# A change to a kernel

A Trainium2 kernel in raw Bass. Each change is traced through the code before it is run; then its result is given, and at the end why.

## The inputs

From the reference program:

~~~python
kernel_name = 'mk_xattn_seq_d1_seqx_r2_4d67ff'
_drawn_inputs = setup_inputs
def setup_inputs(seed: int=0):
    np.random.seed(seed)
    _w = jnp.asarray
    def _rec_inputs():
        import jax
        import jax.numpy as jnp
        _rk = jax.random.key(seed)
        x = -0.0002928 + 1 * jax.random.normal(jax.random.fold_in(_rk, 1), (8, 224, 512), jnp.float32)
        _lenS = 224 - jax.random.randint(jax.random.fold_in(_rk, 7), (8,), 0, max(1, 224 // 4) + 1, jnp.int32)
        _lenS2 = 750 - jax.random.randint(jax.random.fold_in(_rk, 8), (8,), 0, max(1, 750 // 4) + 1, jnp.int32)
        _ctx_1024P = jax.random.normal(jax.random.fold_in(_rk, 11), (8, 16, 512), jnp.float32)
        _ctx_1024c = jax.random.dirichlet(jax.random.fold_in(_rk, 511), 0.3 * jnp.ones((16,), jnp.float32), (8, 750))
        _ctx_1024t = jnp.einsum('bsk,bkd->bsd', _ctx_1024c, _ctx_1024P)
        _ctx_1024t = _ctx_1024t * jax.lax.rsqrt(jnp.mean(jnp.square(_ctx_1024t)) + 1e-12) * 0.953939
        ctx_1024 = -1.39393e-06 + 0.999914 * (_ctx_1024t + 0.3 * jax.random.normal(jax.random.fold_in(_rk, 611), (8, 750, 512), jnp.float32))
        return (x, ctx_1024)
    x, ctx_1024 = _rec_inputs()
    def _L0_xattn_setup():
        import jax, jax.numpy as jnp
        import numpy as np
        D_MODEL = 512
        HEADS = 16
        D_K = D_MODEL // HEADS
        key = jax.random.key(seed)
        ks = jax.random.split(key, 12)
        B, S = (2, 1024)
        s = 1.0 / np.sqrt(D_MODEL)
        return {'queries': jax.random.normal(ks[0], (B, S, D_MODEL), jnp.float32), 'keys': jax.random.normal(ks[1], (B, S, D_MODEL), jnp.float32), 'values': jax.random.normal(ks[2], (B, S, D_MODEL), jnp.float32), 'Wq': jax.random.normal(ks[3], (D_MODEL, D_MODEL), jnp.float32) * s, 'bq': jnp.zeros((D_MODEL,), jnp.float32), 'Wk': jax.random.normal(ks[4], (D_MODEL, D_MODEL), jnp.float32) * s, 'bk': jnp.zeros((D_MODEL,), jnp.float32), 'Wv': jax.random.normal(ks[5], (D_MODEL, D_MODEL), jnp.float32) * s, 'bv': jnp.zeros((D_MODEL,), jnp.float32), 'Wo': jax.random.normal(ks[6], (D_MODEL, D_MODEL), jnp.float32) * s, 'bo': jnp.zeros((D_MODEL,), jnp.float32), 'gamma': jnp.ones((D_MODEL,), jnp.float32), 'beta': jnp.zeros((D_MODEL,), jnp.float32)}
    _L0_xattn_all = _L0_xattn_setup()
    _L0_xattn_in = {k: v for k, v in _L0_xattn_all.items() if k in ('Wq', 'bq', 'Wk', 'bk', 'Wv', 'bv', 'Wo', 'bo', 'gamma', 'beta')}
    del _L0_xattn_all
    return {'x': x, 'ctx_1024': ctx_1024, 'L0_xattn_Wq': _L0_xattn_in['Wq'], 'L0_xattn_bq': _L0_xattn_in['bq'], 'L0_xattn_Wk': _L0_xattn_in['Wk'], 'L0_xattn_bk': _L0_xattn_in['bk'], 'L0_xattn_Wv': _L0_xattn_in['Wv'], 'L0_xattn_bv': _L0_xattn_in['bv'], 'L0_xattn_Wo': _L0_xattn_in['Wo'], 'L0_xattn_bo': _L0_xattn_in['bo'], 'L0_xattn_gamma': _L0_xattn_in['gamma'], 'L0_xattn_beta': _L0_xattn_in['beta']}
def setup_inputs(seed=0):
    import zlib
    import numpy as np
    out = dict(_drawn_inputs(seed))
    spreads = {'L0_xattn_bq': (0.0, 0.422),
     'L0_xattn_bk': (0.0, 0.8),
     'L0_xattn_bv': (0.0, 0.1),
     'L0_xattn_bo': (0.0, 0.1),
     'L0_xattn_gamma': (1.0, 0.2),
     'L0_xattn_beta': (0.0, 0.1)}
    factors = {}
    for name, (base, spread) in spreads.items():
        noise = np.random.default_rng([zlib.crc32(name.encode()), seed]).standard_normal(out[name].shape)
        drawn = base * np.exp(spread * noise) if base else spread * noise
        out[name] = jnp.asarray(drawn.astype(out[name].dtype))
    for name, factor in factors.items():
        out[name] = (out[name] * factor).astype(out[name].dtype)
    return out
~~~

## The kernel

This version passes the check below. Parts that the changes do not touch are left out, as marked.

~~~python
from contextlib import ExitStack
import concourse.bass as bass
from concourse import mybir
F32 = mybir.dt.float32
F16 = mybir.dt.float16
ALU = mybir.AluOpType
ACT = mybir.ActivationFunctionType
AX = mybir.AxisListType
WSCALE = 16.0
DMA = 16
def build(nc, x, ctx_tokens, Wq, bq, Wk, bk, Wv, bv, Wo, bo, gamma, beta, out):
    B, NQ, D = x.shape
    NK = ctx_tokens.shape[1]
    HEADS = 16
    DK = D // HEADS
    P = 128
    DT = D // P
    QP = NQ // 2
    KT = 6
    KP = NK // KT
    KH = NK // 2
    HG = P // DK
    UNITS = HEADS // HG
    UNIT = 2 * HG
    STEPS = UNIT * UNITS
    LAST = B - 1
    SCORE_SCALE = 1.0 / (WSCALE * WSCALE * float(DK) ** 0.5)
    SPLIT_ROWS = ((0, 0), (1, 0), (0, 1))
    STACK_ROWS = DK * len(SPLIT_ROWS)
    STACK_DMAS = 4
    CT = -(-NK // P)
    CTX_TILES = [slice(P * i, min(P * i + P, NK)) for i in range(CT)]
    X_TILES = [slice(P * i, min(P * i + P, NQ)) for i in range(2)]
    ROW_BLOCK = 16
    NK_PAD = -(-NK // ROW_BLOCK) * ROW_BLOCK
    HALF_TILES = CT // 2
    BANK_COLS = 512
    RING = 2
    PIECES = 3 * HG
    EVEN = (((0, 0, 0),) * 2 + ((2, 0, 0),) * 6) * UNITS
    PIECES_IN = ((0, 0, 0), (0, 0, 0), (1, 1, 1), (1, 0, 0), (1, 1, 0), (1, 1, 1), (1, 0, 0), (1, 1, 0)) * UNITS
    AHEAD, INSIDE, BEHIND = range(3)
    WARM_UP = 8
    KEEP_UP = 4
    MAX_SCALE = 1024.0
    NU = B * UNITS
    VECTOR_HEADS = (HG * (NU - 1) - 2, HG * (NU - 1) - 1)
    assert QP * 2 == NQ and KP * KT == NK and UNITS % 2 == 0 and STACK_ROWS + HG <= P and KT == 6
    assert all(sum(sum(n) for n in PIECES_IN[i:i + UNIT]) == PIECES for i in range(0, STEPS, UNIT))
    VISIT = 1
    OWN = {0: ("K", 2, 1), 2: ("Q", 2), 4: ("K", 3, 1), 5: ("V", 3), 7: ("V", 4), 8: ("Q", 3), 10: ("V", 5)}
    NEXT = {12: ("K", 0, 0), 13: ("K", 1, 0), 15: ("V", 0), 16: ("V", 1), 21: ("K", 0, 1), 23: ("K", 1, 1), 24: ("Q", 0),
            26: ("Q", 1), 28: ("V", 2), 29: ("K", 2, 0), 31: ("K", 3, 0)}
    SPLIT = {1: (("ctxT", 0), ("ctxT", 1)), 2: (("ctxT", 2),), 9: (("ctxT", 3), ("ctxT", 4)), 10: (("ctxT", 5),),
             17: (("xT", 0), ("xT", 1))}
    SPLIT_ORDER = [t for s in sorted(SPLIT) for t in SPLIT[s]]
    SPLIT_SLOTS = 4
    FIRST_READERS = (("K", 0, 0), ("K", 0, 1), ("Q", 0))
    LAST_READERS = {("ctxT", 2): ("V", 3), ("ctxT", 3): ("V", 4), ("ctxT", 4): ("V", 5), ("ctxT", 5): ("V", 5),
                    ("xT", 0): ("Q", 3), ("xT", 1): ("Q", 3)}
    OUTPUT = {18: ("O", 0), 20: ("O", 1)}
    LATE = {12: ("V", 0), 13: ("V", 1), 15: ("V", 2)}
    TASK_BANKS = 2
    IN_BANKS = (0, 1, 2, 4, 5, 7)
    VISIT_BANK = IN_BANKS.index(VISIT) % TASK_BANKS
    EARLY = {s: t for s, t in NEXT.items() if t not in LATE.values()}
    EARLY_V = [t[1] for t in NEXT.values() if t[0] == "V"]
    assert all(s % UNIT in IN_BANKS and s % UNIT != VISIT for t in (OWN, NEXT, OUTPUT) for s in t) and len(IN_BANKS) % TASK_BANKS == 0
    assert not OWN.keys() & NEXT.keys() and not (OWN.keys() | NEXT.keys()) & OUTPUT.keys()
    O_STEPS = sorted(OUTPUT)
    SUMS_BEHIND = 2
    STAGES = {**{("attend", k): (2, VISIT) for k in range(KT)}, "sum_keys": (2, SUMS_BEHIND), "copy": (2, 3), ("invert", 0): (2, 4),
              ("invert", 1): (2, 4), "scale": (2, 5), "high": (2, 6), "low": (2, 7)}
    SPREAD = {**{("attend", k): (2, 2 + k) for k in range(KT)}, "sum_keys": (2, 7), "copy": (3, 0), ("invert", 0): (3, 1),
              ("invert", 1): (3, 2), "scale": (3, 3), "high": (3, 4), "low": (3, 5)}
    SPREAD_FROM = NU - UNITS
    TAIL = {NU - 3: {"copy": 0, ("invert", 0): 1, ("invert", 1): 2, "scale": 3, "high": 4, "low": 5},
            NU - 2: {**{("attend", k): max(k, 1) for k in range(KT)}, "sum_keys": 5, "copy": 6, ("invert", 0): 7, ("invert", 1): 8,
                     "scale": 9, "high": 10, "low": 10},
            NU - 1: {"copy": 11, ("invert", 0): 12, ("invert", 1): 13, "scale": 14, "high": 15, "low": 16}}
    HIGH_STEP, LOW_STEP = STAGES["high"][1], STAGES["low"][1]
    GAMMA_STEPS = (3 * UNIT + 2, 3 * UNIT + 5)
    SUM_STEPS = ((1, 4, 0), (1, 5, 1), (1, 7, 2), (2, 0, 3))
    assert UNIT + LOW_STEP < O_STEPS[0] and O_STEPS[1] < 2 * UNIT + HIGH_STEP
    STEP_OF = {t: s for s, t in {**OWN, **NEXT, **OUTPUT}.items()}
    SPLIT_KINDS = ("ctxT", "xT", "K", "Q", "W")
    prologue = [("W", "k", 0)] + [("ctxT", i) for i in range(3)] + [("xT", 0), ("xT", 1), ("W", "k", 1), ("W", "k", 2), ("K", 0, 0),
                ("K", 1, 0), ("W", "k", 3), ("ctxT", 3), ("ctxT", 4), ("ctxT", 5), ("K", 2, 0), ("W", "q", 0), ("W", "q", 1),
                ("K", 0, 1), ("Q", 0), ("W", "q", 2), ("W", "q", 3), ("K", 1, 1), ("W", "v", 0), ("W", "v", 1), ("Q", 1),
                ("W", "v", 2), ("W", "v", 3), ("K", 3, 0), ("W", "o", 0), ("V", 0), ("W", "o", 1), ("W", "o", 2), ("V", 1),
                ("W", "o", 3), ("V", 2)]
    PRO = len(prologue)
    PRO_BIASES = prologue.index(("K", 0, 0))
    def prologue_inputs(t):
        if t[0] not in "KQV":
            return []
        found = [("W", "v", f) for f in range(DT)] if t[0] == "V" else [("W", t[0].lower(), t[1])]
        return found + inputs_of(t)
    def tasks_of(b):
        known = isinstance(b, int)
        found = dict(OWN) if not known or b < B else {}
        found.update(NEXT if not known or b < LAST - 1 else EARLY if b == LAST - 1 else LATE if b == LAST else {})
        found.update(OUTPUT if not known or b > 0 else {})
        return found
    def is_last(u):
        return isinstance(u, int) and u == NU - 1
    def vector_sums(n):
        return isinstance(n, int) and n in VECTOR_HEADS
    def sums_on_gpsimd(n):
        return n - sum(i < n for i in VECTOR_HEADS) if isinstance(n, int) else n
    def has_next(b):
        return not isinstance(b, int) or b < LAST
    def for_next(b, s):
        return s in NEXT and has_next(b)
    def has_output(b):
        return OUTPUT.items() <= tasks_of(b).items()
    def iteration_tasks(b):
        found, splits = {}, 0
        for place, (s, t) in enumerate(sorted(tasks_of(b).items())):
            found[s] = (t, place, splits)
            splits += t[0] in SPLIT_KINDS
        return found
    def tasks_before(b):
        if isinstance(b, int):
            return PRO + sum(len(tasks_of(i)) for i in range(b))
        return PRO - len(OUTPUT) + (len(OWN) + len(NEXT) + len(OUTPUT)) * b
    def splits_before(b):
        return len([t for t in prologue if t[0] in SPLIT_KINDS]) + len([t for t in {**OWN, **NEXT}.values() if t[0] in SPLIT_KINDS]) * b
    def inputs_of(t):
        if t[0] == "Q":
            return [("xT", 0), ("xT", 1)]
        first, n = (KP * t[1], KP) if t[0] == "V" else (KH * t[2], KH)
        return [("ctxT", i) for i in range(first // P, (first + n - 1) // P + 1)]
    def split_place(t):
        return SPLIT_ORDER.index(t), SPLIT_ORDER.index(t) % SPLIT_SLOTS
    def slot_before(t):
        n, slot = split_place(t)
        same = [i for i in range(len(SPLIT_ORDER)) if i % SPLIT_SLOTS == slot]
        at = same.index(n)
        return (SPLIT_ORDER[same[at - 1]], 0) if at else (SPLIT_ORDER[same[-1]], 1)
    def rows_of(t):
        tokens = (CTX_TILES if t[0] == "ctxT" else X_TILES)[t[1]]
        return tokens.stop - tokens.start
    def batch_of(t, s, b):
        return b - 1 if s in OUTPUT else b + 1 if for_next(b, s) else b
    def saved_by(b, step):
        found = sorted(tasks_of(b))
        if step < 0:
            return -1 if step < -1 and not (isinstance(b, int) and b == 0) else 0
        return sum(s <= step for s in found)
    def user_before(s):
        i = IN_BANKS.index(s % UNIT) - TASK_BANKS
        return s - s % UNIT + IN_BANKS[i] - (UNIT if i < 0 else 0)
    with ExitStack() as stack:
        def sb(name, shape, dt=F32):
            return stack.enter_context(nc.sbuf_tensor(name, shape, dt))
        def psum(name, shape):
            return stack.enter_context(nc.psum_tensor(name, shape, F32))
        def sem(name):
            return stack.enter_context(nc.semaphore(name))
# ... lines 161 to 166 left out
        PRO_BANKS = len(pro_banks)
        SUMS = 256
# ... lines 169 to 172 left out
        ctxT = sb("ctxT", [P, 2, DT, NK_PAD], F16)
        xT = sb("xT", [P, 2, DT, NQ], F16)
        KQ = NK + NQ
# ... lines 176 to 179 left out
        probsT = sb("probsT", [P, 2, HG, KT, NQ])
# ... lines 181 to 183 left out
        pair_sums = sb("pair_sums", [P, 3, NQ])
# ... lines 185 to 206 left out
        bias_loaded, rows_loaded, bias_turned = sem("bias_loaded"), sem("rows_loaded"), sem("bias_turned")
        resid_loaded = sem("resid_loaded")
        stacked = [[sem(f"stacked{g}_{h}") for h in range(HG)] for g in range(UNITS)]
        stored = sem("stored")
        scores_ready, maxima_turned, scoresT_ready = sem("scores_ready"), sem("maxima_turned"), sem("scoresT_ready")
        task_ready, attn_ready, sums_ready = sem("task_ready"), sem("attn_ready"), sem("sums_ready")
        maxima_saved, probs_ready, attn_copied = sem("maxima_saved"), sem("probs_ready"), sem("attn_copied")
        high_saved, attn_high_saved = sem("high_saved"), sem("attn_high_saved")
        top_ready, task_saved = sem("top_ready"), sem("task_saved")
        top_zero = sem("top_zero")
        recip_ready, attn_scaled, attn_low_saved = sem("recip_ready"), sem("attn_scaled"), sem("attn_low_saved")
        last_sums_ready, last_ready = sem("last_sums_ready"), sem("last_ready")
        stats_ready, mean_ready, centered, bias_ready = sem("stats_ready"), sem("mean_ready"), sem("centered"), sem("bias_ready")
        ones_ready, ident_zero, ident_ready = sem("ones_ready"), sem("ident_zero"), sem("ident_ready")
        pick_zero, pick_ready = sem("pick_zero"), sem("pick_ready")
        pair_sums_ready, two_sums_ready, head_sums_ready = sem("pair_sums_ready"), sem("two_sums_ready"), sem("head_sums_ready")
        const_ready, resid_ready, var_eps_ready, rstd_ready = sem("const_ready"), sem("resid_ready"), sem("var_eps_ready"), sem("rstd_ready")
        gamma_turned = sem("gamma_turned")
        y_scaled, y_ready = sem("y_scaled"), sem("y_ready")
        def need(eng, s, value):
            if not isinstance(value, int) or value > 0:
                eng.wait_ge(s, value)
        def dram(t, b):
            return t[b] if isinstance(b, int) else t[bass.ds(b, 1)].rearrange("a t d -> (a t) d")
        def batches(eng, iteration):
            iteration(0, 0)
            with eng.Fori(0, (LAST - 2) // 2) as pair:
                iteration(2 * pair + 1, 1)
                iteration(2 * pair + 2, 0)
            for b in (LAST - 2, LAST - 1, LAST, B):
                iteration(b, b % 2)
        def unit_before(b, g, back):
            u = UNITS * b + g - back
            return u if not isinstance(u, int) or 0 <= u < NU else None
        def due(stage, b, s):
            if isinstance(b, int) and b == B:
                return [(u, u % UNITS) for u in TAIL if TAIL[u].get(stage) == s]
            found = []
            for stages in (STAGES, SPREAD):
                back, at = stages[stage]
                u = unit_before(b, s // UNIT, back)
                spread = isinstance(u, int) and u >= SPREAD_FROM
                if s % UNIT == at and u is not None and spread == (stages is SPREAD):
                    found.append((u, (s // UNIT - back) % UNITS))
            return found
        def head_and_tiles(u, piece):
            if is_last(u):
                return piece % HG, piece // HG
            return piece // 3, piece % 3
        def has_step(b, s):
            return not isinstance(b, int) or 0 <= STEPS * b + s < STEPS * B
        def task_bank(b, s):
            if isinstance(b, int) and b == B:
                return ps_task[:, O_STEPS.index(s)]
            if isinstance(b, int) and b == LAST and s >= 2 * UNIT:
                return ps_task[:, 1 - VISIT_BANK]
            return ps_task[:, IN_BANKS.index(s % UNIT) % TASK_BANKS]
        def to_save(b, s):
            at, of = (s - 1, b) if s else (STEPS - 1, b - 1)
            if isinstance(of, int) and of < 0 or at not in tasks_of(of):
                return None
            t, place, splits = iteration_tasks(of)[at]
            return t, tasks_before(of) + place, splits_before(of) + splits, task_bank(of, at), batch_of(t, at, of), for_next(of, at)
# ... lines 270 to 279 left out
        def pieces_of(b, s, *places):
            table = EVEN if isinstance(b, int) and (b == B or b == LAST and s >= UNIT) else PIECES_IN
            first = sum(sum(n) for n in table[s - s % UNIT:s])
            return [first + i for place in places for i in range(sum(table[s][:place]), sum(table[s][:place + 1]))]
# ... lines 284 to 295 left out
        def ctx_home(b, half):
            return ctx_in_first if isinstance(b, int) and b == 0 and half == 1 else ctx_in
        def tokens_in(t, batch):
            return ctx_home(batch, t[1] // HALF_TILES)[:, t[1] % HALF_TILES] if t[0] == "ctxT" else x_in[:, t[1]]
        def padded_rows(t):
            return -(-rows_of(t) // ROW_BLOCK) * ROW_BLOCK
        def tokens_turned(t):
            of = ctxT if t[0] == "ctxT" else xT
            start = P * t[1]
            return of[:, :, :, start:start + padded_rows(t)]
        block = stack.enter_context(nc.Block())
        @block.sync
        def _(sp):
            def load_ctx(b, half):
                tokens, home = dram(ctx_tokens, b), ctx_home(b, half)
                whole = [i for i in range(HALF_TILES * half, HALF_TILES * half + HALF_TILES) if rows_of(("ctxT", i)) == P]
                sp.dma_start(home[:, 0:len(whole)],
                             tokens[P * whole[0]:P * whole[-1] + P].rearrange("(k p) d -> p k d", p=P)).then_inc(ctx_loaded[half], DMA)
                if len(whole) < HALF_TILES:
                    last = CTX_TILES[-1]
                    sp.dma_start(home[0:last.stop - last.start, HALF_TILES - 1], tokens[last]).then_inc(ctx_loaded[half], DMA)
            def load_x(b):
                for i, rows_of_x in enumerate(X_TILES):
                    sp.dma_start(x_in[0:rows_of(("xT", i)), i], dram(x, b)[rows_of_x]).then_inc(x_loaded, DMA)
            def turn(t):
                sp.dma_start_transpose(tokens_turned(t),
                                       token_parts[0:padded_rows(t), split_place(t)[1]].rearrange("p a d -> p (a d)")).then_inc(turned[t], DMA)
            def load_resid(b):
                sp.dma_start(resid[0:QP], dram(x, b).rearrange("(q p) d -> p q d", p=QP)).then_inc(resid_loaded, DMA)
# ... lines 325 to 334 left out
            def store(b, q):
                sp.dma_start(dram(out, b).rearrange("(q p) d -> p q d", p=QP)[:, q], y[0:QP, q]).then_inc(stored, DMA)
            def load_w(w, W):
                sp.dma_start(w_in[:, "qkvo".index(w)], W.rearrange("(t p) d -> p t d", p=P)).then_inc(w_loaded[w][0], DMA)
            def load_wk_rows(f):
                sp.dma_start(w_in[:, "qkvo".index("k"), f], Wk[P * f:P * f + P]).then_inc(w_loaded["k"][f], DMA)
# ... lines 341 to 360 left out
            def iteration(b, parity):
                tasks = iteration_tasks(b)
                before = tasks_before(b)
                def after(*kinds):
                    return before + max(tasks[STEP_OF[t]][1] for t in kinds) + 1
                def wait_split(t):
                    sp.wait_ge(token_low_saved, len(SPLIT_ORDER) * b + split_place(t)[0] + 1)
                def turn_when_free(t):
                    sp.wait_ge(task_ready, after(LAST_READERS[t]) if t in LAST_READERS else before)
                    sp.sem_inc(split_seen, 1)
                    wait_split(t)
                    sp.sem_inc(split_seen, 1)
                    turn(t)
                def store_half(q):
                    if isinstance(b, int) and b == B:
                        sp.wait_ge(last_ready, q + 1)
                    else:
                        sp.wait_ge(y_ready, 2 * (b - 1) + q + 1)
                    store(b - 1, q)
                more_loads = has_next(b) and not (isinstance(b, int) and b == LAST - 1)
                def fill(g, *kinds):
                    sp.wait_ge(task_saved, after(*kinds))
                    fill_stack(g)
                if has_next(b):
                    for i in range(2):
                        turn_when_free(("ctxT", i))
                    wait_split(("ctxT", 2))
                    load_ctx(b + 1, 1)
                    turn_when_free(("ctxT", 2))
                if 0 in tasks:
                    fill(2, ("K", 2, 1), ("Q", 2))
                if has_next(b):
                    for i in range(3, CT):
                        turn_when_free(("ctxT", i))
                    if more_loads:
                        load_ctx(b + 2, 0)
                if 0 in tasks:
                    fill(3, ("K", 3, 1), ("Q", 3))
                if has_next(b):
                    for i in range(2):
                        turn_when_free(("xT", i))
                    if more_loads:
                        load_x(b + 2)
                    fill(0, ("K", 0, 0), ("K", 0, 1), ("Q", 0))
                if has_output(b):
                    for q in range(2):
                        store_half(q)
                if has_next(b):
                    fill(1, ("K", 1, 0), ("K", 1, 1), ("Q", 1))
                if has_output(b) and has_step(b, 0):
                    sp.wait_ge(stored, 2 * DMA * b)
                    load_resid(b)
# ... lines 413 to 415 left out
        def _(pe):
# ... lines 417 to 476 left out
            def turn_maxima(u, g):
                pe.wait_ge(top_ready, UNIT * (u + 1))
                need(pe, probs_ready, PIECES * u - 1)
                for q in range(2):
                    last = nc.tensor.transpose(ps_scoresT[:, 0, QP * q:QP * q + QP], top[0:QP, g % 2, HG * q:HG * q + P],
                                               ident[0:QP, 0:QP])
                last.then_inc(maxima_turned, 1)
            def scores_keymajor(u, g, piece):
                h, j = head_and_tiles(u, piece)
                if piece == 0:
                    pe.wait_ge(maxima_saved, u + 1)
                elif piece == 1:
                    need(pe, probs_ready, PIECES * u)
                else:
                    pe.wait_ge(probs_ready, PIECES * u + piece - 1)
                for i in range(2):
                    k = 2 * j + i
                    last = nc.tensor.matmul(ps_scoresT[0:KP, piece % 2, NQ * i:NQ * i + NQ],
                                            stacks[:, g, h, KP * k:KP * k + KP], stacks[:, g, h, Qc],
                                            start=True, stop=True)
                last.then_inc(scoresT_ready, 1)
            def attend(u, g, k, batch, of_batch):
                if k == 0:
                    pe.wait_ge(probs_ready, PIECES * (u + 1))
                    if isinstance(u, int) and u >= SPREAD_FROM:
                        pe.wait_ge(attn_copied, u)
                if g == 0 and k not in EARLY_V:
                    place = next(place for t, place, _ in iteration_tasks(batch).values() if t == ("V", k))
                    pe.wait_ge(task_saved, tasks_before(batch) + place + 1)
                for h in range(HG):
                    c = DK * h
                    last = nc.tensor.matmul(ps_attn[c:c + DK, 0:NQ], v[of_batch][0:KP, k, P * g + c:P * g + c + DK],
                                            probsT[0:KP, g % 2, h, k, :], start=(k == 0), stop=(k == KT - 1),
                                            tile_position=(0, c))
                last.then_inc(attn_ready, 1)
            def attend_last(k):
                u, g = NU - 1, UNITS - 1
                pe.wait_ge(probs_ready, PIECES * u + HG * (k // 2 + 1))
                for bank, signal in ((0, attn_ready), (1, sums_ready)):
                    for h in range(HG):
# ... lines 517 to 521 left out
                    if bank == 0 or k == KT - 1:
                        last.then_inc(signal, 1)
            def sum_keys(u, g):
                pe.wait_ge(head_sums_ready, sums_on_gpsimd(HG * (u + 1)))
                if isinstance(u, int):
                    need(pe, last_sums_ready, sum(n < HG * (u + 1) for n in VECTOR_HEADS))
                for h in range(HG):
                    c = DK * h
                    last = nc.tensor.matmul(ps_attn[c:c + DK, SUMS:SUMS + NQ], ones[0:KP, :], head_sums[0:KP, g % 2, h, :],
                                            start=True, stop=True, tile_position=(0, c))
                last.then_inc(sums_ready, 1)
# ... lines 533 to 551 left out
            def iteration(b, parity):
                tasks = iteration_tasks(b)
                before = tasks_before(b)
                for s in range(STEPS):
                    g = s // UNIT
                    if has_step(b, s + 1):
                        scores((s + 1) % STEPS, b if s < STEPS - 1 else b + 1)
                    u = unit_before(b, g, 1)
                    if u is not None:
                        if s % UNIT == 0:
                            turn_maxima(u, (g - 1) % UNITS)
                        for piece in pieces_of(b, s, AHEAD):
                            scores_keymajor(u, (g - 1) % UNITS, piece)
                    if due(("attend", 0), b, s) and not (isinstance(b, int) and b == B):
                        pe.wait_ge(task_saved, before + saved_by(b, s - TASK_BANKS))
                    for k in range(KT):
                        for u, g_u in due(("attend", k), b, s):
                            attend(u, g_u, k, b if g >= 2 else b - 1, parity if g >= 2 else 1 - parity)
                    if s % UNIT != SUMS_BEHIND:
                        for u, g_u in due("sum_keys", b, s):
                            sum_keys(u, g_u)
                    if isinstance(b, int) and b == B:
                        for k in range(KT):
                            if s == 4 + k:
                                attend_last(k)
                    if s in tasks:
                        t, place, _ = tasks[s]
                        alone = isinstance(b, int) and b == LAST and s >= 2 * UNIT
                        pe.wait_ge(task_saved, before + (saved_by(b, s - 1 if alone else user_before(s)) if not (isinstance(b, int) and b == B) else 0))
                        if t in FIRST_READERS:
                            for i in inputs_of(t):
                                pe.wait_ge(turned[i], DMA * batch_of(t, s, b))
                        visited = visit_before(b, s)
                        if visited is not None:
                            pe.wait_ge(attn_copied, visited + 1)
                        if isinstance(b, int) and b == B:
                            project_output(t[1], task_bank(b, s), [UNITS - 1], b - 1).then_inc(task_ready, 1)
                        else:
                            u = unit_before(b, g, 1)
                            inside = [(u, (g - 1) % UNITS, piece) for piece in pieces_of(b, s, INSIDE)] if u is not None else []
                            task(t, before + place, task_bank(b, s), batch_of(t, s, b), inside)
                    u = unit_before(b, g, 1)
                    if u is not None:
                        for piece in pieces_of(b, s, *((BEHIND,) if s in tasks else (INSIDE, BEHIND))):
                            scores_keymajor(u, (g - 1) % UNITS, piece)
                    if s % UNIT == SUMS_BEHIND:
                        for u, g_u in due("sum_keys", b, s):
                            sum_keys(u, g_u)
                    if isinstance(b, int) and b == B and s == 2 * UNIT - 1:
                        pe.wait_ge(task_saved, before)
                        pe.wait_ge(attn_copied, NU - 1)
                        for at, (t, _, _) in tasks.items():
                            project_output(t[1], task_bank(b, at), range(UNITS - 1), b - 1)
            batches(pe, iteration)
        @block.scalar
        def _(act):
            def high_part(t, n, bank):
                if t[0] not in SPLIT_KINDS:
                    return
                act.wait_ge(task_ready, n + 1)
                dst, src, b16 = split_views(t, bank, 0)
                if b16 is not None:
# ... lines 614 to 616 left out
            def token_high(t, batch):
                if t[0] == "ctxT":
                    act.wait_ge(ctx_loaded[t[1] // HALF_TILES], DMA * (1 + t[1] // HALF_TILES) * (batch + 1))
                else:
                    act.wait_ge(x_loaded, DMA * len(X_TILES) * (batch + 1))
                held, back = slot_before(t)
                need(act, turned[held], DMA * (batch - back))
                rows_in = slice(0, padded_rows(t))
                nc.scalar.copy(token_parts[rows_in, split_place(t)[1], 0], tokens_in(t, batch)[rows_in]).then_inc(token_high_saved, 1)
            def save_maxima(u, g):
                act.wait_ge(maxima_turned, u + 1)
                nc.scalar.activation(stacks[STACK_ROWS:STACK_ROWS + HG, g, :, Qc],
                                     ps_scoresT[0:HG, 0:1, 0:NQ].broadcast_to([HG, HG, NQ]),
                                     ACT.Copy, scale=1.0 / MAX_SCALE).then_inc(maxima_saved, 1)
            def exp(u, g, piece):
                h, j = head_and_tiles(u, piece)
                act.wait_ge(scoresT_ready, PIECES * u + piece + 1)
                if piece == 0:
                    need(act, attn_ready, KT * (u - 1))
                    need(act, pair_sums_ready, HG * (u - 1))
                nc.scalar.activation(probsT[0:KP, g % 2, h, 2 * j:2 * j + 2, :].rearrange("p k q -> p (k q)"),
                                     ps_scoresT[0:KP, piece % 2, 0:2 * NQ], ACT.Exp, scale=SCORE_SCALE).then_inc(probs_ready, 1)
            def copy_attn(u):
                act.wait_ge(sums_ready, u + 1)
                need(act, attn_low_saved, u)
                source = (ps_attn if not is_last(u) else ps_scores[:, 0]).rearrange("p (a q) -> p a q", a=2)
                nc.scalar.copy(attn_sums[:], source[:, :, 0:NQ]).then_inc(attn_copied, 1)
            def center(q, batch):
                act.wait_ge(mean_ready, 2 * batch + q + 1)
                nc.scalar.activation(y[0:QP, q], y[0:QP, q], ACT.Identity, bias=mean_var[0:QP, q, 0:1],
                                     scale=-1.0).then_inc(centered, 1)
            def attn_high(u, g, task_n):
                act.wait_ge(attn_scaled, u + 1)
                if task_n is not None:
                    act.wait_ge(task_ready, task_n)
                nc.scalar.activation(attn_parts[:, 0, g, :], attn, ACT.Identity,
                                     bias=bias16["v"][:, g:g + 1]).then_inc(attn_high_saved, 1)
            for n, t in enumerate(prologue):
                if n == PRO_BIASES:
                    act.wait_ge(bias_ready, 3)
                high_part(t, n, pro_banks[n % PRO_BANKS])
            def iteration(b, parity):
# ... lines 659 to 688 left out
        def _(dve):
            def save_task(t, n, splits, bank, batch, parity):
                kind = t[0]
                if kind in SPLIT_KINDS:
                    dst, src, b16 = split_views(t, bank, 1)
                    high = split_views(t, bank, 0)[0]
                    dve.wait_ge(high_saved, splits + 1)
                    if kind == "W":
                        nc.vector.scalar_tensor_tensor(dst, src, WSCALE, high, ALU.mult, ALU.subtract).then_inc(task_saved, 1)
                    elif b16 is not None:
                        nc.vector.scalar_tensor_tensor(dst, src, b16, high, ALU.add, ALU.subtract).then_inc(task_saved, 1)
                    else:
                        nc.vector.tensor_tensor(dst, src, high, ALU.subtract).then_inc(task_saved, 1)
                elif kind == "V":
                    dve.wait_ge(task_ready, n + 1)
                    nc.vector.tensor_copy(v[parity][0:KP, t[1]], bank[0:KP, :]).then_inc(task_saved, 1)
                else:
                    q = t[1]
                    dve.wait_ge(task_ready, n + 1)
                    if q == 0:
                        dve.wait_ge(resid_ready, 2 * (batch + 1))
                    nc.vector.scalar_tensor_tensor(y[0:QP, q], bank[0:QP, :], 1.0 / (WSCALE * WSCALE), resid[0:QP, q],
                                                   ALU.mult, ALU.add).then_inc(task_saved, 1)
                    dve.wait_ge(task_saved, n + 1)
                    nc.vector.bn_stats(stats[0:QP, q], y[0:QP, q]).then_inc(stats_ready, 1)
            def token_low(t, batch):
                dve.wait_ge(token_high_saved, len(SPLIT_ORDER) * (batch - 1) + split_place(t)[0] + 1)
                rows_in, slot = slice(0, padded_rows(t)), split_place(t)[1]
                nc.vector.tensor_tensor(token_parts[rows_in, slot, 1], tokens_in(t, batch)[rows_in], token_parts[rows_in, slot, 0],
                                        ALU.subtract).then_inc(token_low_saved, 1)
            def mean_of(q):
                nc.vector.bn_aggr(mean_var[0:QP, q], stats[0:QP, q]).then_inc(mean_ready, 1)
            def times_gamma(q, batch):
                dve.wait_ge(centered, 2 * batch + q + 1)
                dve.wait_ge(rstd_ready, 2 * batch + q + 1)
                nc.vector.scalar_tensor_tensor(y[0:QP, q], y[0:QP, q], rstd[0:QP, q:q + 1], rows["gamma"][0:QP],
                                               ALU.mult, ALU.mult).then_inc(y_scaled, 1)
            def last_beta(q, batch):
                dve.wait_ge(y_scaled, 2 * batch + q + 1)
                nc.vector.tensor_tensor(y[0:QP, q], y[0:QP, q], rows["beta"][0:QP], ALU.add).then_inc(last_ready, 1)
            def row_max(s, T, unit):
                g, h, q = s // UNIT, s % UNIT // 2, s % 2
                if s % UNIT == 0:
                    need(dve, maxima_turned, unit - 1)
                dve.wait_ge(scores_ready, T + 1)
                nc.vector.tensor_reduce(top[0:QP, g % 2, HG * q + h:HG * q + h + 1], ps_scores[0:QP, s % RING, 0:NK],
                                        AX.X, ALU.max).then_inc(top_ready, 1)
            def invert_sums(u, half):
                cols = slice(QP * half, QP * half + QP)
                dve.wait_ge(attn_copied, u + 1)
                nc.vector.reciprocal(recip[:, cols], recip[:, cols]).then_inc(recip_ready, 1)
            def scale_attn(u):
                dve.wait_ge(recip_ready, 2 * (u + 1))
                nc.vector.tensor_tensor(attn, attn, recip, ALU.mult).then_inc(attn_scaled, 1)
            def sum_head(u, g, h):
                dve.wait_ge(probs_ready, PIECES * u + 3 * h + 3)
                nc.vector.tensor_reduce(head_sums[0:KP, g % 2, h, :], probsT[0:KP, g % 2, h].rearrange("p k q -> p q k"),
                                        AX.X, ALU.add).then_inc(last_sums_ready, 1)
            def attn_low(u, g):
                dve.wait_ge(attn_high_saved, u + 1)
                nc.vector.scalar_tensor_tensor(attn_parts[:, 1, g, :], attn, bias16["v"][:, g:g + 1],
                                               attn_parts[:, 0, g, :], ALU.add, ALU.subtract).then_inc(attn_low_saved, 1)
            nc.vector.memset(top[:], 0.0).then_inc(top_zero, 1)
            splits = 0
            for n, t in enumerate(prologue):
                if n == PRO_BIASES:
                    dve.wait_ge(bias_turned, 1)
                    for i, w in enumerate("kqv"):
                        nc.vector.tensor_scalar(bias16[w][:], ps_scoresT[:, 0, DT * i:DT * i + DT], WSCALE, None,
                                                ALU.mult).then_inc(bias_ready, 1)
                    dve.wait_ge(bias_ready, 3)
                save_task(t, n, splits, pro_banks[n % PRO_BANKS], 0, 0)
                splits += t[0] in SPLIT_KINDS
            dve.wait_ge(top_zero, 1)
            row_max(0, 0, 0)
            def iteration(b, parity):
                tasks = iteration_tasks(b)
                before = tasks_before(b)
                for s in range(STEPS):
                    T = STEPS * b + s
                    g = s // UNIT
                    if has_output(b) and s - 2 in O_STEPS:
                        dve.wait_ge(stats_ready, 2 * (b - 1) + O_STEPS.index(s - 2) + 1)
                    saved = to_save(b, s)
                    if saved is not None and saved[0][0] == "V":
                        t, n, splits, bank, batch, of_next = saved
                        save_task(t, n, splits, bank, batch, 1 - parity if of_next and s else parity)
                    if has_step(b, s + 1):
                        row_max((s + 1) % STEPS, T + 1, UNITS * b + (s + 1) // UNIT)
                    if has_output(b) and s - 2 in O_STEPS:
                        mean_of(O_STEPS.index(s - 2))
                    if saved is not None and saved[0][0] != "V":
                        t, n, splits, bank, batch, of_next = saved
                        save_task(t, n, splits, bank, batch, parity)
                    for back, i, h in SUM_STEPS:
                        u = unit_before(b, g, back)
                        if u is not None and s % UNIT == i and vector_sums(HG * u + h):
                            sum_head(u, (g - back) % UNITS, h)
                    for half in range(2):
                        for u, _ in due(("invert", half), b, s):
                            invert_sums(u, half)
                    for u, _ in due("scale", b, s):
                        scale_attn(u)
                    for u, g_u in due("low", b, s):
                        attn_low(u, g_u)
                    if has_next(b):
                        for t in SPLIT.get(s, ()):
                            token_low(t, b + 1)
                    if has_output(b) and s in GAMMA_STEPS:
                        dve.wait_ge(gamma_turned, 1)
                        times_gamma(GAMMA_STEPS.index(s), b - 1)
                        if isinstance(b, int) and b == B:
                            last_beta(GAMMA_STEPS.index(s), b - 1)
            batches(dve, iteration)
        @block.gpsimd
        def _(pool):
            nc.gpsimd.memset(ident[:], 0.0).then_inc(ident_zero, 1)
            pool.wait_ge(ident_zero, 1)
            nc.gpsimd.affine_select(out=ident[:], in_=ident[:], compare_op=ALU.not_equal, fill=1.0, base=0,
                                    pattern=[[-1, P]], channel_multiplier=1).then_inc(ident_ready, 1)
            nc.gpsimd.memset(ones[:], 1.0).then_inc(ones_ready, 1)
            nc.gpsimd.memset(eps[:], 1e-5).then_inc(const_ready, 1)
            nc.gpsimd.memset(minus_half[:], -0.5).then_inc(const_ready, 1)
            pool.wait_ge(const_ready, 2)
            nc.gpsimd.memset(stacks[STACK_ROWS:STACK_ROWS + HG, :, :, Kc], 0.0).then_inc(pick_zero, 1)
            pool.wait_ge(pick_zero, 1)
            for g in range(UNITS):
                k_rows = stacks[STACK_ROWS:STACK_ROWS + HG, g, :, Kc]
                last = nc.gpsimd.affine_select(out=k_rows, in_=k_rows, compare_op=ALU.not_equal, fill=-MAX_SCALE,
                                               base=0, pattern=[[-1, HG], [0, NK]], channel_multiplier=1)
            last.then_inc(pick_ready, 1)
            pool.wait_ge(pick_ready, 1)
            def sum_head(u, g, h):
                n = sums_on_gpsimd(HG * u + h)
                pool.wait_ge(probs_ready, PIECES * u + 3 * h + 3)
                need(pool, head_sums_ready, n)
                nc.gpsimd.tensor_tensor(pair_sums[0:KP], probsT[0:KP, g % 2, h, 0:3, :], probsT[0:KP, g % 2, h, 3:6, :],
                                        ALU.add).then_inc(pair_sums_ready, 1)
                if h == 0:
                    need(pool, sums_ready, u - 1)
                pool.wait_ge(pair_sums_ready, n + 1)
                nc.gpsimd.tensor_tensor(head_sums[0:KP, g % 2, h, :], pair_sums[0:KP, 0], pair_sums[0:KP, 1],
                                        ALU.add).then_inc(two_sums_ready, 1)
                pool.wait_ge(two_sums_ready, n + 1)
                nc.gpsimd.tensor_tensor(head_sums[0:KP, g % 2, h, :], head_sums[0:KP, g % 2, h, :], pair_sums[0:KP, 2],
                                        ALU.add).then_inc(head_sums_ready, 1)
            def add_bo(q, batch):
                if q == 0:
                    pool.wait_ge(resid_loaded, DMA * (batch + 1))
                nc.gpsimd.tensor_tensor(resid[0:QP, q], resid[0:QP, q], rows["bo"][0:QP], ALU.add).then_inc(resid_ready, 1)
            def rstd_of(q, batch):
                pool.wait_ge(mean_ready, 2 * batch + q + 1)
                nc.gpsimd.tensor_tensor(var_eps[0:QP, q:q + 1], mean_var[0:QP, q, 1:2], eps[0:QP], ALU.add).then_inc(var_eps_ready, 1)
                pool.wait_ge(var_eps_ready, 2 * batch + q + 1)
                nc.gpsimd.tensor_tensor(rstd[0:QP, q:q + 1], var_eps[0:QP, q:q + 1], minus_half[0:QP], ALU.pow).then_inc(rstd_ready, 1)
            def plus_beta(q, batch):
                pool.wait_ge(y_scaled, 2 * batch + q + 1)
                nc.gpsimd.tensor_tensor(y[0:QP, q], y[0:QP, q], rows["beta"][0:QP], ALU.add).then_inc(y_ready, 1)
            pool.wait_ge(rows_loaded, 3 * DMA)
            nc.gpsimd.tensor_scalar(rows["gamma"][0:QP], rows["gamma"][0:QP], -1.0, None, ALU.mult).then_inc(gamma_turned, 1)
            def iteration(b, parity):
                for s in range(STEPS):
                    g = s // UNIT
                    for back, i, h in SUM_STEPS:
                        u = unit_before(b, g, back)
                        if u is not None and s % UNIT == i and not vector_sums(HG * u + h) and not is_last(u):
                            sum_head(u, (g - back) % UNITS, h)
                    if has_output(b):
                        for q in range(2):
                            if s == 9 + q:
                                add_bo(q, b - 1)
                            if s == O_STEPS[q] + 2:
                                rstd_of(q, b - 1)
                        for q in range(2):
                            if s == GAMMA_STEPS[q] + 1 and not (isinstance(b, int) and b == B):
                                plus_beta(q, b - 1)
            batches(pool, iteration)
_INS = ["x", "ctx_1024", "L0_xattn_Wq", "L0_xattn_bq", "L0_xattn_Wk", "L0_xattn_bk", "L0_xattn_Wv", "L0_xattn_bv",
        "L0_xattn_Wo", "L0_xattn_bo", "L0_xattn_gamma", "L0_xattn_beta"]
def kernel(**inputs):
    import numpy as np
    import concourse.bacc as bacc
    from concourse.bass_utils import run_bass_kernel_spmd
    nc = bacc.Bacc("TRN2", target_bir_lowering=False, num_devices=1)
    arrays, args = {}, []
    for name in _INS:
        a = np.ascontiguousarray(inputs[name])
        arrays[f"in_{name}"] = a
        args.append(nc.dram_tensor(f"in_{name}", a.shape, mybir.dt.from_np(a.dtype), kind="ExternalInput").ap())
    result = nc.dram_tensor("out_y", inputs["x"].shape, F32, kind="ExternalOutput").ap()
# ... lines 879 to 882 left out
~~~

## The check

Each version is built for the chip and then run in the instruction-level simulator with its race detector on. The run must end, and the outputs must be finite and agree with the reference within bounds. A version can fail by a data race, a semaphore race, a deadlock, NaN or inf, wrong values, a read of memory that it has not written, or a refusal by the build. The simulator fills memory that was never written with NaN and refuses most reads of bytes that still belong to an earlier tile.

## Change 1, to the kernel above

~~~diff
--- before.py
+++ after.py
@@ -48,9 +48,9 @@
     assert QP * 2 == NQ and KP * KT == NK and UNITS % 2 == 0 and STACK_ROWS + HG <= P and KT == 6
     assert all(sum(sum(n) for n in PIECES_IN[i:i + UNIT]) == PIECES for i in range(0, STEPS, UNIT))
     VISIT = 1
-    OWN = {0: ("K", 2, 1), 2: ("Q", 2), 4: ("K", 3, 1), 5: ("V", 3), 7: ("V", 4), 8: ("Q", 3), 10: ("V", 5)}
-    NEXT = {12: ("K", 0, 0), 13: ("K", 1, 0), 15: ("V", 0), 16: ("V", 1), 21: ("K", 0, 1), 23: ("K", 1, 1), 24: ("Q", 0),
-            26: ("Q", 1), 28: ("V", 2), 29: ("K", 2, 0), 31: ("K", 3, 0)}
+    OWN = {0: ("K", 2, 1), 2: ("Q", 2), 4: ("K", 3, 1), 5: ("V", 3), 7: ("Q", 3), 8: ("V", 4), 10: ("V", 5)}
+    NEXT = {12: ("K", 0, 0), 13: ("K", 1, 0), 15: ("V", 0), 16: ("V", 1), 21: ("K", 0, 1), 23: ("K", 1, 1), 24: ("V", 2),
+            26: ("Q", 0), 28: ("Q", 1), 29: ("K", 2, 0), 31: ("K", 3, 0)}
     SPLIT = {1: (("ctxT", 0), ("ctxT", 1)), 2: (("ctxT", 2),), 9: (("ctxT", 3), ("ctxT", 4)), 10: (("ctxT", 5),),
              17: (("xT", 0), ("xT", 1))}
     SPLIT_ORDER = [t for s in sorted(SPLIT) for t in SPLIT[s]]
@@ -68,8 +68,7 @@
     assert all(s % UNIT in IN_BANKS and s % UNIT != VISIT for t in (OWN, NEXT, OUTPUT) for s in t) and len(IN_BANKS) % TASK_BANKS == 0
     assert not OWN.keys() & NEXT.keys() and not (OWN.keys() | NEXT.keys()) & OUTPUT.keys()
     O_STEPS = sorted(OUTPUT)
-    SUMS_BEHIND = 2
-    STAGES = {**{("attend", k): (2, VISIT) for k in range(KT)}, "sum_keys": (2, SUMS_BEHIND), "copy": (2, 3), ("invert", 0): (2, 4),
+    STAGES = {**{("attend", k): (2, VISIT) for k in range(KT)}, "sum_keys": (2, VISIT), "copy": (2, 2), ("invert", 0): (2, 4),
               ("invert", 1): (2, 4), "scale": (2, 5), "high": (2, 6), "low": (2, 7)}
     SPREAD = {**{("attend", k): (2, 2 + k) for k in range(KT)}, "sum_keys": (2, 7), "copy": (3, 0), ("invert", 0): (3, 1),
               ("invert", 1): (3, 2), "scale": (3, 3), "high": (3, 4), "low": (3, 5)}
@@ -78,8 +77,11 @@
             NU - 2: {**{("attend", k): max(k, 1) for k in range(KT)}, "sum_keys": 5, "copy": 6, ("invert", 0): 7, ("invert", 1): 8,
                      "scale": 9, "high": 10, "low": 10},
             NU - 1: {"copy": 11, ("invert", 0): 12, ("invert", 1): 13, "scale": 14, "high": 15, "low": 16}}
+    FOURTH = HG - 1
     HIGH_STEP, LOW_STEP = STAGES["high"][1], STAGES["low"][1]
-    GAMMA_STEPS = (3 * UNIT + 2, 3 * UNIT + 5)
+    RSTD_STEPS = (2 * UNIT + 5, 2 * UNIT + 7)
+    GAMMA_STEPS = (3 * UNIT, 3 * UNIT + 1)
+    BETA_STEPS = (3 * UNIT, 3 * UNIT + 2)
     SUM_STEPS = ((1, 4, 0), (1, 5, 1), (1, 7, 2), (2, 0, 3))
     assert UNIT + LOW_STEP < O_STEPS[0] and O_STEPS[1] < 2 * UNIT + HIGH_STEP
     STEP_OF = {t: s for s, t in {**OWN, **NEXT, **OUTPUT}.items()}
@@ -219,6 +221,7 @@
         stats_ready, mean_ready, centered, bias_ready = sem("stats_ready"), sem("mean_ready"), sem("centered"), sem("bias_ready")
         ones_ready, ident_zero, ident_ready = sem("ones_ready"), sem("ident_zero"), sem("ident_ready")
         pick_zero, pick_ready = sem("pick_zero"), sem("pick_ready")
+        fourth_sums_ready = sem("fourth_sums_ready")
         pair_sums_ready, two_sums_ready, head_sums_ready = sem("pair_sums_ready"), sem("two_sums_ready"), sem("head_sums_ready")
         const_ready, resid_ready, var_eps_ready, rstd_ready = sem("const_ready"), sem("resid_ready"), sem("var_eps_ready"), sem("rstd_ready")
         gamma_turned = sem("gamma_turned")
@@ -387,14 +390,14 @@
                     wait_split(("ctxT", 2))
                     load_ctx(b + 1, 1)
                     turn_when_free(("ctxT", 2))
-                if 0 in tasks:
+                if has_step(b, 0):
                     fill(2, ("K", 2, 1), ("Q", 2))
                 if has_next(b):
                     for i in range(3, CT):
                         turn_when_free(("ctxT", i))
                     if more_loads:
                         load_ctx(b + 2, 0)
-                if 0 in tasks:
+                if has_step(b, 0):
                     fill(3, ("K", 3, 1), ("Q", 3))
                 if has_next(b):
                     for i in range(2):
@@ -567,9 +570,8 @@
                     for k in range(KT):
                         for u, g_u in due(("attend", k), b, s):
                             attend(u, g_u, k, b if g >= 2 else b - 1, parity if g >= 2 else 1 - parity)
-                    if s % UNIT != SUMS_BEHIND:
-                        for u, g_u in due("sum_keys", b, s):
-                            sum_keys(u, g_u)
+                    for u, g_u in due("sum_keys", b, s):
+                        sum_keys(u, g_u)
                     if isinstance(b, int) and b == B:
                         for k in range(KT):
                             if s == 4 + k:
@@ -594,9 +596,6 @@
                     if u is not None:
                         for piece in pieces_of(b, s, *((BEHIND,) if s in tasks else (INSIDE, BEHIND))):
                             scores_keymajor(u, (g - 1) % UNITS, piece)
-                    if s % UNIT == SUMS_BEHIND:
-                        for u, g_u in due("sum_keys", b, s):
-                            sum_keys(u, g_u)
                     if isinstance(b, int) and b == B and s == 2 * UNIT - 1:
                         pe.wait_ge(task_saved, before)
                         pe.wait_ge(attn_copied, NU - 1)
@@ -633,7 +632,8 @@
                 act.wait_ge(scoresT_ready, PIECES * u + piece + 1)
                 if piece == 0:
                     need(act, attn_ready, KT * (u - 1))
-                    need(act, pair_sums_ready, HG * (u - 1))
+                    need(act, pair_sums_ready, FOURTH * (u - 1))
+                    need(act, fourth_sums_ready, u - 1)
                 nc.scalar.activation(probsT[0:KP, g % 2, h, 2 * j:2 * j + 2, :].rearrange("p k q -> p (k q)"),
                                      ps_scoresT[0:KP, piece % 2, 0:2 * NQ], ACT.Exp, scale=SCORE_SCALE).then_inc(probs_ready, 1)
             def copy_attn(u):
@@ -744,6 +744,11 @@
                 dve.wait_ge(probs_ready, PIECES * u + 3 * h + 3)
                 nc.vector.tensor_reduce(head_sums[0:KP, g % 2, h, :], probsT[0:KP, g % 2, h].rearrange("p k q -> p q k"),
                                         AX.X, ALU.add).then_inc(last_sums_ready, 1)
+            def add_fourth(u, g):
+                dve.wait_ge(probs_ready, PIECES * (u + 1))
+                dve.wait_ge(head_sums_ready, sums_on_gpsimd(HG * u + FOURTH))
+                nc.vector.tensor_tensor(pair_sums[0:KP], probsT[0:KP, g % 2, FOURTH, 0:3, :], probsT[0:KP, g % 2, FOURTH, 3:6, :],
+                                        ALU.add).then_inc(fourth_sums_ready, 1)
             def attn_low(u, g):
                 dve.wait_ge(attn_high_saved, u + 1)
                 nc.vector.scalar_tensor_tensor(attn_parts[:, 1, g, :], attn, bias16["v"][:, g:g + 1],
@@ -784,6 +789,8 @@
                         u = unit_before(b, g, back)
                         if u is not None and s % UNIT == i and vector_sums(HG * u + h):
                             sum_head(u, (g - back) % UNITS, h)
+                        elif u is not None and s % UNIT == i and h == FOURTH and not is_last(u):
+                            add_fourth(u, (g - back) % UNITS)
                     for half in range(2):
                         for u, _ in due(("invert", half), b, s):
                             invert_sums(u, half)
@@ -820,13 +827,17 @@
             pool.wait_ge(pick_ready, 1)
             def sum_head(u, g, h):
                 n = sums_on_gpsimd(HG * u + h)
-                pool.wait_ge(probs_ready, PIECES * u + 3 * h + 3)
                 need(pool, head_sums_ready, n)
-                nc.gpsimd.tensor_tensor(pair_sums[0:KP], probsT[0:KP, g % 2, h, 0:3, :], probsT[0:KP, g % 2, h, 3:6, :],
-                                        ALU.add).then_inc(pair_sums_ready, 1)
+                if h < FOURTH:
+                    pool.wait_ge(probs_ready, PIECES * u + 3 * h + 3)
+                    nc.gpsimd.tensor_tensor(pair_sums[0:KP], probsT[0:KP, g % 2, h, 0:3, :], probsT[0:KP, g % 2, h, 3:6, :],
+                                            ALU.add).then_inc(pair_sums_ready, 1)
                 if h == 0:
                     need(pool, sums_ready, u - 1)
-                pool.wait_ge(pair_sums_ready, n + 1)
+                if h < FOURTH:
+                    pool.wait_ge(pair_sums_ready, FOURTH * u + h + 1)
+                else:
+                    pool.wait_ge(fourth_sums_ready, u + 1)
                 nc.gpsimd.tensor_tensor(head_sums[0:KP, g % 2, h, :], pair_sums[0:KP, 0], pair_sums[0:KP, 1],
                                         ALU.add).then_inc(two_sums_ready, 1)
                 pool.wait_ge(two_sums_ready, n + 1)
@@ -857,10 +868,10 @@
                         for q in range(2):
                             if s == 9 + q:
                                 add_bo(q, b - 1)
-                            if s == O_STEPS[q] + 2:
+                            if s == RSTD_STEPS[q]:
                                 rstd_of(q, b - 1)
                         for q in range(2):
-                            if s == GAMMA_STEPS[q] + 1 and not (isinstance(b, int) and b == B):
+                            if s == BETA_STEPS[q] and not (isinstance(b, int) and b == B):
                                 plus_beta(q, b - 1)
             batches(pool, iteration)
 _INS = ["x", "ctx_1024", "L0_xattn_Wq", "L0_xattn_bq", "L0_xattn_Wk", "L0_xattn_bk", "L0_xattn_Wv", "L0_xattn_bv",
~~~

### Trace

**Step 1. Hunks in order.**
- `OWN`: `("Q", 3)` moves from step 8 to 7, `("V", 4)` from 7 to 8. `NEXT`: V2 from 28 to 24, Q0 from 24 to 26, Q1 from 26 to 28.
- `STAGES`: `sum_keys` moves to step 1, `copy` from 3 to 2. `SUMS_BEHIND` goes.
- New `FOURTH`, `RSTD_STEPS` (21, 23), `GAMMA_STEPS` (24, 25; was 26, 29), `BETA_STEPS` (24, 26; was 27, 30).
- New semaphore `fourth_sums_ready`.
- SP: `0 in tasks` becomes `has_step(b, 0)`.
- PE: `sum_keys` is always issued directly after `attend`; the later block goes.
- ACT `exp`: WAR counts on `pair_sums_ready` and `fourth_sums_ready`.
- DVE: `add_fourth` writes `pair_sums`; its call sits in the `SUM_STEPS` loop.
- GpSimd: `sum_head` skips the first add for h = 3; `rstd_of` and `plus_beta` move.

**Step 2. Constants and asserts.** HG = 4, UNIT = 8, UNITS = 4, STEPS = 32, B = 8, NU = 32. The sets of steps in `OWN` and `NEXT` are unchanged, so the two asserts on them hold. `LATE` is unchanged, and `EARLY` drops V0, V1 and V2 at steps 15, 16 and 24. `EARLY_V` is still 0, 1, 2.

**Step 3. Moved tasks: are their inputs there?** V2 at 24 covers tokens 250..374, tiles 1 and 2. K00 at 12 covers 0..374, tiles 0 to 2, and is in `FIRST_READERS`, so PE has waited for `turned` on all of them. Q0 at 26 waits for both xT tiles, and Q1 follows at 28. V4 at step 8 covers 500..624, tiles 3 and 4, of the current batch. Inputs close.

**Step 4. Are tiles overwritten too soon?** ctxT tile 3 waits for V4's `task_ready` through `after(LAST_READERS[t])`, computed from `tasks[STEP_OF[t]][1]`, so it follows the move. K31 at 4 and V3 at 5, its other readers, have lower places. xT waits for Q3, still the last Q of the batch. Tiles 0 and 1 wait for `before`; no OWN task reads below token 375.

**Step 5. Stack 3.** `fill(3, ("K", 3, 1), ("Q", 3))` overwrites stack 3 after Q3 is saved. Who still reads it? Unit 4(b-1)+3 runs its key-major pieces in iteration b, steps 0..7. The sums of `PIECES_IN` are 3, 1, 2, 3, 1, 2 for steps 2..7; step 7 is `(1, 1, 0)`, so piece 10 goes AHEAD and piece 11 INSIDE the Q3 task. Nothing is BEHIND. Before, Q3 stood at step 8, clear of every piece; now the last piece sits in the same task whose `task_ready` starts the chain. The Trainium skill (the TensorE page) states that MATMULs start and complete in program order, so a `task_ready` on the task's final matmul covers a piece placed inside it. The body of `task` is left out. Stack 0 (units read in steps 8..15, fill after 26) and stack 1 (steps 16..23, fill after 28) have room.

**Step 6. Banks.** Q3 at step 7 takes index 5, bank 1; `attend` at step 9 waits for `saved_by(b, 7)`, which includes Q3. V4 at step 8 takes bank 0, and its user before is step 5 (index 4, bank 0). V2, Q0 and Q1 take banks by step in the same way. A split task at a step 7 mod 8 already exists (K11 at 23), with the attend of step 25 waiting for it.

**Step 7. V buffer.** V2 for b+1 is written at step 24 or later into `v[1 - parity]`. Its last reader, unit 4(b-1)+3, attends at step 9 of iteration b, and V0 is already written there at step 15. The next read is step 17 of iteration b+1. For LAST, V2 is at 15; unit 28's attend at 18 waits for tasks through step 16.

**Step 8. `pair_sums` between DVE and GpSimd.** For u = 0, GpSimd does h = 0, 1, 2 with `pair_sums_ready` 1, 2, 3 and `head_sums_ready` 1, 2, 3. `add_fourth(0)` waits for `head_sums_ready` 3, the completion of the third add that reads `pair_sums[:, 2]`. GpSimd h = 3 waits for `fourth_sums_ready` 1. For u = 1, h = 0 waits for `head_sums_ready` 4 before overwriting. Middle, u = 13: h = 2 waits for 3·13+3 = 42; `add_fourth` waits for 55. Each semaphore has one incrementing engine. Both inputs and the output are fp32 SBUF at partition 0, legal for the engine.

**Step 9. Last units.** `VECTOR_HEADS` are 122 and 123, unit 30's h = 2 and 3. The first DVE branch takes them, so `add_fourth` runs for units 0..29 only. Unit 30's h = 1 expects 90+2 = 92, the total produced. Unit 31 is excluded on both engines. `exp(31, piece 0)` wants 3·30 = 90 and 30 fourth sums: exactly units 0..29.

**Step 10. probsT overwritten while DVE reads?** Unit u reuses the slot of u-2, and `need(act, fourth_sums_ready, u - 1)` counts units 0..u-2. The three other heads are counted by `FOURTH * (u - 1)`. Ordered.

**Step 11. Deadlock around the earlier sums.** At window w, u = w-2. DVE step 0 does `row_max` of step 1, whose scores PE issued at step 0, then waits for unit u's exps, whose pieces PE issued by step 7 of window w-1. GpSimd h = 3 follows, PE's `sum_keys` at step 1 takes it, then `copy_attn` at step 2. `exp` for u+2 comes only in window w+1. `copy_attn` needs `attn_low_saved` of the preceding unit, done in DVE step 7 of w-1. No printed wait points forward.

**Step 12. PSUM of the sums.** Columns SUMS..SUMS+223 share the bank with the attention columns. `start=True` there clears bits after all six k are complete in PE order, and data stays. Copy reads after `sums_ready`; the next bank-1 task at step 4 awaits `attn_copied`, subject to the left-out `visit_before`. Unit 28's spread attend at window 30 waits for `attn_copied` 28, that is unit 27's copy.

**Step 13. Normalisation.** Means come at DVE steps 20 and 22, `rstd_of` at 21 and 23, gamma at 24 and 25. GpSimd at 24 does h = 3 first, which needs `add_fourth`, placed before `times_gamma` in the DVE step; then `plus_beta(0)` takes `y_scaled`. At 26 the second follows DVE step 25. At B, `last_beta` waits for `y_scaled` itself. Could `times_gamma` at 24 wait for a `center` that ACT reaches only later? The ACT schedule is in the left-out `iteration`; a late step there would stall, but no printed line places it so. `mean_ready` is up by then.

**Step 14. SP order.** `fill(0)` follows Q0's save near step 27, then the stores wait for `y_ready` (steps 24 and 26), then `fill(1)` after about 29. Scores for stack 0 are next issued at step 31. No cycle. `has_step(b, 0)` is true exactly for b < 8, the same as `0 in tasks`.

**Step 15. Forecast.** Every printed count closes. The riskiest new access is the DVE write of `pair_sums`, closed by `dve.wait_ge(head_sums_ready, sums_on_gpsimd(HG * u + FOURTH))`. Residual risks are the stack-3 refill against piece 11 and where ACT calls `center`; both rest on unseen lines. A pass is expected.

Verdict before the run: it passes the check (chance of passing: 77 in 100).

### Result

The version passed the check. It also gave the right result on a Trainium2 chip.

## Why change 1 passed

A near version failed with a data race:

~~~text
RaceCondition: Single-core race (core 0)
WRITE(ctxT) without proper synchronization with prior op READ(ctxT) which is PE instruction #264, but this WRITE is only synchronized with PE instructions through #261. The current op is SDMA packets on HWDGE queue of SP (qSPDynamicHW) engines 0,1,2,3,4,5,6,7,8,9,10,11,12,13,14,15 (#58 on engine 0).
Prior Instruction I-1242 :  PE Matmult out=[dt.float32@ps_task_set:[[1024, 128], [1, 375]]] in=[dt.float16@ctxT_set+375:[[6016, 128], [1, 375]], dt.float16@wkT_set+2304:[[4096, 128], [1, 128]]] start_tensor_calc=False stop_tensor_calc=False tile_size=(128, 128) tile_position=(0, 0) 
[cut]
~~~

From that version to this one:

~~~diff
--- before.py
+++ after.py
@@ -49,5 +49,5 @@
     assert all(sum(sum(n) for n in PIECES_IN[i:i + UNIT]) == PIECES for i in range(0, STEPS, UNIT))
     VISIT = 1
-    OWN = {0: ("V", 3), 2: ("K", 2, 1), 4: ("Q", 2), 5: ("K", 3, 1), 7: ("Q", 3), 8: ("V", 4), 10: ("V", 5)}
+    OWN = {0: ("K", 2, 1), 2: ("Q", 2), 4: ("K", 3, 1), 5: ("V", 3), 7: ("Q", 3), 8: ("V", 4), 10: ("V", 5)}
     NEXT = {12: ("K", 0, 0), 13: ("K", 1, 0), 15: ("V", 0), 16: ("V", 1), 21: ("K", 0, 1), 23: ("K", 1, 1), 24: ("V", 2),
             26: ("Q", 0), 28: ("Q", 1), 29: ("K", 2, 0), 31: ("K", 3, 0)}
~~~

The tightest place is the refill of ctxT tile 2, tokens 256..383. SP guards it with one count: `sp.wait_ge(task_ready, after(LAST_READERS[t]) if t in LAST_READERS else before)`, and the table names `("ctxT", 2): ("V", 3)`. That is sound only if V3 has the highest place among the OWN tasks that touch tile 2. K21 and K31 cover tokens 375..749, so they read 375..383 of it as well. Here `OWN = {0: ("K", 2, 1), 2: ("Q", 2), 4: ("K", 3, 1), 5: ("V", 3), ...` puts V3 after both, and the Trainium skill's TensorE page says matmuls complete in program order, so V3's count covers them.

The near version had V3 at step 0, K21 at 2 and K31 at 5, with the table unchanged. Its message fits: an SP DMA write of ctxT, ordered only through PE #261, against PE #264 reading `ctxT_set+375`, 375 columns wide, which is the shape of a second-half K task. The weight offset 2304 points to K21 (likely; the layout of that buffer is left out), and the write is likely tile 2's transpose. The rule is in the code, and the message shows it being broken.

The trace in hindsight. The forecast was right, but the deciding place was passed over. Step 4 tests tiles 0, 1 and 3 and xT, and never tile 2, whose guard V3 must follow K21 at 0 and K31 at 4.

Step 4 is also false in "K31 at 4 and V3 at 5, its other readers": tile 3 is tokens 384..511, and K21 at step 0 (375..749) reads it too. V4 at 8 still follows all three, so the closing stands.

The other counts hold on recount: 55, 42, 92, 90 and 30.

Steps 5, 12 and 13 leaned on the left-out `task`, `visit_before` and ACT `iteration`. The passing run settles their doubts for the simulator, and the chip run gave the right result.

To carry over. When tasks are reordered and a buffer's refill waits on one named last reader, list for each tile every task whose token range overlaps it, partial overlaps at tile edges included, and check that the named one still comes last.
